# A change to a kernel

A Trainium2 kernel in raw Bass. Each change is traced through the code before it is run; then its result is given, and at the end why.

## The inputs

From the reference program:

~~~python
kernel_name = 'mk_gnn_resnorm_d4_gnn_r16_a76f2f'
~~~

The reference program's inputs, by name, type and shape:

~~~text
x: float32 [6250, 256]
src: int32 [100000]
dst: int32 [100000]
edge_attr_128: float32 [100000, 128]
edge_weight: float32 [100000]
L0_gnn_W: float32 [256, 256]
L0_gnn_b: float32 [256]
L1_gnn_W1: float32 [256, 256]
L1_gnn_b1: float32 [256]
L1_gnn_W2: float32 [256, 256]
L1_gnn_b2: float32 [256]
L1_gnn_eps: float32 []
L1_gnn_gamma: float32 [256]
L1_gnn_beta: float32 [256]
L2_gnn_eps: float32 [1]
L2_gnn_W1: float32 [256, 256]
L2_gnn_b1: float32 [256]
L2_gnn_g1: float32 [256]
L2_gnn_be1: float32 [256]
L2_gnn_W2: float32 [256, 256]
L2_gnn_b2: float32 [256]
L2_gnn_g2: float32 [256]
L2_gnn_be2: float32 [256]
L3_gnn_w_W: float32 [256, 256]
L3_gnn_w_b: float32 [256]
L3_gnn_ew_W: float32 [128, 256]
L3_gnn_ew_b: float32 [256]
L3_gnn_a_W: float32 [768, 1]
L3_gnn_a_b: float32 [1]
~~~

## The kernel

This version passes the check below. Parts that the changes do not touch are left out, as marked.

~~~python
from contextlib import ExitStack
import concourse.bass as bass
from concourse import mybir
P = 128
ALU = mybir.AluOpType
ACT = mybir.ActivationFunctionType
F32 = mybir.dt.float32
I32 = mybir.dt.int32
BF16 = mybir.dt.bfloat16
F32R = mybir.dt.float32r
U8 = mybir.dt.uint8
AX_X = mybir.AxisListType.X
N_NODES = 6250
N_EDGES = 100000
D = 256
D_EDGE = 128
KC = D // P
T = -(-N_NODES // P)
LAST = N_NODES - (T - 1) * P
NPAD = T * P
COLS = 784
EP = N_EDGES // COLS
TAIL = N_EDGES - EP * COLS
EVEN = EP // 16 * 16
SLOPE = 0.2
LN_EPS = 1e-5
BN_EPS = 1e-5
G = 8
RG = 4
R = G * RG
BIN = 16
FULL = BIN * P
SLOTS = T * BIN
SUMS = SLOTS + T
GROUPS = SLOTS // G
# ... lines 36 to 38 left out
ITERS = -(-MOST_SLOTS // R)
SLOTS3 = ITERS * R
GROUPS3 = SLOTS3 // G
RG3 = 5
R3 = G * RG3
HALF = G // 2
FRONT = P
# ... lines 46 to 50 left out
UC = 7
CH = SLOTS // UC
CB = T // UC
RS = 3
WS = 2 * D
RINGS = (RS, RS, RG, RG3)
# ... lines 57 to 76 left out
HW = D + 1
SB = 4
NB = -(-T // SB)
NJ = -(-T // 2)
JOB_LAG = 3
JOBS_INSIDE = ITERS - JOB_LAG
assert RG3 > JOB_LAG and ITERS % RG3 == 1 and ITERS > 2 * RG3
assert T % 2 and all((2 * j + 3) * BIN + 2 * j + 2 <= R * (j + JOB_LAG) for j in range(JOBS_INSIDE))
assert JOBS_INSIDE == ROUNDS - 1 == NJ - 2
# ... lines 86 to 91 stand in the diff
    if not isinstance(n, int) or n > 0:
        eng.wait_ge(sem, n)
def rounds(eng, n, body, first=True):
    if first:
        body(0)
# ... lines 97 to 105 left out
def staggered(eng, ahead, behind):
    def body(b, q, nt):
# ... lines 108 to 112 left out
def in_job(j):
    return 1 if isinstance(j, int) and j == NJ - 1 else 2
# ... lines 115 to 117 left out
def all_jobs(eng, body):
    body(0)
    with eng.Fori(1, NJ - 1) as j:
        body(j)
    body(NJ - 1)
# ... lines 123 to 127 left out
def group_of(r, k):
    return r * RG + (k + 2)
def bin_of(r, k):
    return r * 2 + (1 + k // 2)
def sums_until(layer, r, k):
    return r * (2 * BIN + 2) + (layer * SUMS + (BIN + 1) * (1 + k // 2) + (k % 2) * (G + 1))
# ... lines 134 to 141 stand in the diff
    return b, u * RG + k
def edge_rounds(eng, edge_round):
# ... lines 144 to 160 left out
def each_batch(body, first=0, end=NB):
    for b in range(first, end):
        body(b, b % 2, min(SB, T - b * SB))
def gnn_program(nc, a, out):
    with ExitStack() as ctx:
        def sb(name, shape, dt=F32):
            return ctx.enter_context(nc.sbuf_tensor(name, shape, dt))
        table = [nc.dram_tensor(f"table{i}", [NPAD, w], F32).ap() for i, w in enumerate((WS, WS, D, HW))]
        rec_src = nc.dram_tensor("rec_src", [LIST + SPARE, 4], F32).ap()
        rec_dst = nc.dram_tensor("rec_dst", [LIST + SPARE, 2], F32).ap()
        def two_names(name, shape):
            with nc.sbuf_tensor(name, shape, F32) as whole:
                pass
            return whole, sb(name + "_parts", shape, F32R)
        X = sb("X", [P, T, D])
        ACC = sb("ACC", [P, T * D])
        ZT, ZT_parts = two_names("ZT", [P, T * HW])
        meta_src = sb("meta_src", [P, SLOTS, 4])
# ... lines 179 to 186 stand in the diff
        donor = sb("donor", [P, 2, 52], U8)
        W = sb("W", [P, 2 * KC, D])
        bc = sb("bc", [P, 3, D])
        ewW = sb("ewW", [P, D])
        xT, xT_parts = two_names("xT", [P, 2, KC, SB * P])
        z1 = sb("z1", [P, SB * D])
        ident = sb("ident", [P, P])
        iota = sb("iota", [P, P])
        ones = sb("ones", [P, P])
        before = sb("before", [P, P])
# ... lines 197 to 200 left out
        small = sb("small", [P, 6, T])
# ... lines 202 to 218 left out
        acc3 = ACC[:, :].rearrange("p (t w) -> p t w", w=D)
# ... lines 220 to 265 left out
        slot_no = reset
# ... lines 267 to 274 left out
        cols = att[:, :, :].rearrange("p i g -> p (i g)")
        bins = corr[:, :, :].rearrange("p i g -> p (i g)")
# ... lines 277 to 282 left out
        unit_rows = [ZT[:, 0:(UC + 1) * P * f].rearrange("p (c e f) -> p c e f", e=P, f=f) for f in (4, 2)]
# ... lines 284 to 297 left out
        left = z1[:, D:3 * D].rearrange("p (i d) -> p i d", i=2)
        split_rows = flat_dst[:, 400:400 + 2 * WS].rearrange("p (i w) -> p i w", w=WS)
# ... lines 300 to 308 stand in the diff
        def norms(n):
            o = 160 + (2 * SB * 12 if n == 2 else 0)
            return cslot[:, o:o + 2 * SB * 12].rearrange("p (q j s) -> p q j s", q=2, j=SB)
# ... lines 312 to 325 left out
        def slot_sum(j):
            return ps[:, j // 2, (j % 2) * D:(j % 2 + 1) * D]
        def list_home(n, c):
            return (7 if c == UC else c), 0
        def list_3(c, i):
            n = min(P, SLOTS3 - c * P)
# ... lines 332 to 334 left out
        def att_bank(q):
# ... lines 336 to 350 stand in the diff
        sem = {n: ctx.enter_context(nc.semaphore(n)) for n in names.split()}
        gathered = [ctx.enter_context(nc.semaphore(f"gathered{i}")) for i in range(RG3)]
        scattered = [ctx.enter_context(nc.semaphore(f"scattered{i}")) for i in range(SG)]
        ln_var = [ctx.enter_context(nc.semaphore(f"ln_var{i}")) for i in range(5)]
        ln_ready = [ctx.enter_context(nc.semaphore(f"ln_ready{i}")) for i in range(5)]
# ... lines 356 to 361 stand in the diff
        WEIGHTS = [80, 160, 192, 256]
# ... lines 363 to 369 left out
        KEYS_IN = 6 * 16
# ... lines 371 to 377 stand in the diff
        def split_home(j):
            return split_last[j - (NJ - 2)] if isinstance(j, int) and j >= NJ - 2 else split_rows
        def ring_slots_3(e):
# ... lines 381 to 387 stand in the diff
            if isinstance(b, int):
                o = b * SB * HW + k * min(SB, T - b * SB) * P
                return ZT[:, o:o + n]
            return ZT[:, bass.ds(b * (SB * HW) + k * (SB * P), n)]
# ... lines 392 to 394 left out
        def own_tiles(eng, which, at, most=T - 1):
            _, found = nc.values_load_multi_w_load_instructions(
                tile_at[0:1, which, at], engines=(eng,), min_val=0, max_val=most,
                skip_runtime_bounds_check_because="a place holds one of T tiles")
# ... lines 399 to 401 left out
        def place(view, j, i):
            t = j * 2 + i
            one = slice(t, t + 1) if isinstance(t, int) else bass.ds(t, 1)
            return view[:, one, :].rearrange("p o d -> p (o d)")
        def pair(flat, j):
            return flat[:, 2 * j * D:(2 * j + in_job(j)) * D] if isinstance(j, int) else flat[:, bass.ds(j * (2 * D), 2 * D)]
# ... lines 408 to 416 left out
        def _(sp):
# ... lines 418 to 465 left out
                             split_rows[:, 0:n, :]).then_inc(sem["table_in"], 16)
            load_attr(0, 0, AR, 1)
            sp.wait_ge(sem["pool_set"], 1)
# ... lines 469 to 485 left out
            sp.wait_ge(sem["pay_set"], 8)
            whole = FRONT + EP * COLS
# ... lines 488 to 495 left out
            def store_parts(j):
                found = own_tiles(mybir.EngineType.SP, 0, places(j))
                sp.wait_ge(sem["parts_ready"], j + 1)
                for i, t in enumerate(found):
                    sp.dma_start(table[1][bass.ds(t * P, P), :], split_home(j)[:, i, :]).then_inc(sem["table_in"], 16)
            def store_x(layer, which):
                def body(j):
                    found = own_tiles(mybir.EngineType.SP, which, places(j))
# ... lines 504 to 520 stand in the diff
                found = own_tiles(mybir.EngineType.SP, 0, nodes_of(b, nt))
                wait(sp, sem["h_step"], b + 1)
                for j, t in enumerate(found):
                    at = b * SB + j
                    one = slice(at, at + 1) if isinstance(at, int) else bass.ds(at, 1)
                    sp.dma_start(table[3][bass.ds(t * P, P), :],
                                 ht[:, one, :].rearrange("p o w -> p (o w)")).then_inc(sem["table_in"], 16)
            batches(sp, store_h)
            def store_out(j):
                found = own_tiles(mybir.EngineType.SP, 0, places(j), T - 1 if in_job(j) == 1 else T - 2)
                sp.wait_ge(sem["rows_done"], j + (ROWS[3] + 1))
# ... lines 532 to 539 left out
        def _(pool):
            pool.memset(ones[:, :], 1.0).then_inc(sem["consts"], 1)
            pool.memset(ident[:, :], 0.0).then_inc(sem["consts"], 1)
            pool.memset(token[:, :], 0.0).then_inc(sem["consts"], 1)
            pool.iota(iota[:, :], [[1, P]], base=0, channel_multiplier=0,
                      allow_small_or_imprecise_dtypes=True).then_inc(sem["consts"], 1)
            pool.iota(slot_no[:, :], [[1, SLOTS3]], base=0, channel_multiplier=0,
                      allow_small_or_imprecise_dtypes=True).then_inc(sem["consts"], 1)
            pool.iota(lane_no[:, :], [[0, 1]], base=0, channel_multiplier=1,
                      allow_small_or_imprecise_dtypes=True).then_inc(sem["consts"], 1)
            pool.wait_ge(sem["consts"], 6)
# ... lines 551 to 559 left out
            pool.memset(X[:, T - 1, :], 0.0).then_inc(sem["pool_set"], 1)
            pool.memset(steps[:, :, :, 0], 0.0).then_inc(sem["pool_set"], 1)
# ... lines 562 to 564 left out
                                       ALU.is_equal).then_inc(sem["marked"], 1)
            pool.wait_ge(sem["bucket_ready"], 1)
# ... lines 567 to 596 left out
                        pool.wait_ge(sem["pay_set"], 3 if c == 0 else 6)
# ... lines 598 to 610 left out
                    pool.wait_ge(sem["summed"], last * G + G + (last * G + G) // BIN)
# ... lines 612 to 637 left out
            def gather(layer):
                width = HW if layer == 3 else D
                ids = meta[layer]
                pool.wait_ge(sem["table_in"], TABLE_IN[layer])
                wait(pool, sem["summed"], layer * SUMS)
                groups = RINGS[layer]
                depth = groups * G
                def slot(s):
                    if layer < 2:
                        return ring_parts[:, ring_place(layer, s // G) * G + s % G, :].bitcast(I32)
                    return (ring, ring_3)[layer - 2][:, s % depth, 0:width]
                rows = table[layer].bitcast(I32) if layer < 2 else table[layer]
                for s in range(SLOTS3 if layer == 3 else SLOTS):
                    if layer < 2 and s % CH == 0:
# ... lines 652 to 657 stand in the diff
                        pool.wait_ge(sem["h_step"], NB + (RING_TILE + s) // SB - OWN_FIRST_BATCH + 1)
# ... lines 659 to 664 stand in the diff
            pool.wait_ge(sem["fill_in"], FILL_IN)
            scatter_src(0, COLS)
# ... lines 667 to 674 left out
                pool.wait_ge(scattered[k], 16 * COLS // SG)
            fetch_list(0, rec_src)
# ... lines 677 to 682 stand in the diff
            gather(3)
        @block.scalar
        def _(act):
            def copy_pay(columns):
                for f, row in ((2, weight_row), (0, key[1]), (1, key[0])):
                    nc.scalar.copy(pay_src[:, columns, f], row[:, columns]).then_inc(sem["pay_set"], 1)
            def copy_list(f):
                nc.scalar.copy(pay_dst[:, :, f], key[f]).then_inc(sem["pay_set"], 1)
            def count_marks(b):
                act.wait_ge(sem["marked"], b - MARKED + 1)
                nc.scalar.activation(mask[:, b, :], mask[:, b, :], ACT.Copy,
                                     accum_out=small[:, 0, b:b + 1]).then_inc(sem["counted"], 1)
            def own_marks(b0, b1):
                for n in range(b0, b1):
                    nc.scalar.activation(below_out, bucket, ACT.Abs, scale=-1.0, bias=iota[:, n:n + 1]).then_inc(sem["act_may"], 1)
                    act.wait_ge(sem["act_may"], (n - MARKED_END) * 2 + 1)
                    nc.scalar.activation(mask[:, n, :], below_out, ACT.Relu, scale=-1.0, bias=ones[:, 0:1],
                                         accum_out=small[:, 0, n:n + 1]).then_inc(sem["act_may"], 1)
                    act.wait_ge(sem["act_may"], (n - MARKED_END) * 2 + 2)
# ... lines 702 to 713 left out
                ins.then_inc(sem["step_ready"], 1)
            act.wait_ge(sem["consts"], 6)
            act.wait_ge(sem["bucket_ready"], 1)
            own_marks(MARKED_END, MARKED_END + 3)
            act.wait_ge(sem["src_in"], SRC_IN)
# ... lines 719 to 724 left out
            act.wait_ge(sem["wT_psum"], 1)
            act.wait_ge(sem["weights_in"], WEIGHTS[0])
            nc.scalar.copy(W[:, KC:2 * KC, :], ps[:, 6, :].rearrange("p (k d) -> p k d", k=KC)).then_inc(sem["wT_ready"], 1)
# ... lines 728 to 735 left out
            act.wait_ge(sem["marked"], MARKED_END - MARKED + 1)
# ... lines 737 to 747 left out
                act.wait_ge(sem["xT_psum"], j + 1)
# ... lines 749 to 753 left out
                wait(act, sem["table_in"], j * 16)
# ... lines 755 to 775 left out
                            act.wait_ge(sem["bucket_ready"], 2)
# ... lines 777 to 788 left out
                act.wait_ge(sem["table_in"], TABLE_IN[0])
# ... lines 790 to 800 left out
                    act.sem_inc(sem["act_may"], 1)
# ... lines 802 to 804 left out
                    ins.then_inc(sem["rows_done"], 1)
                    if layer == 0:
                        act.wait_ge(sem["table_in"], j * (2 * 16) + TABLE_IN[0])
                        act.sem_inc(sem["act_may"], 1)
# ... lines 809 to 813 left out
                    act.wait_ge(sem["rows_done"], j + (ROWS[layer] + 1))
                    act.sem_inc(sem["act_may"], 1)
                    nc.scalar.activation(pair(ACC, j), ones[:, 0:1].to_broadcast([P, in_job(j) * D]), ACT.Copy,
                                         scale=0.0).then_inc(sem["acc_zeroed"], 1)
# ... lines 818 to 820 left out
                act.wait_ge(sem["xT_psum"], j + (XB[layer] + 1))
# ... lines 822 to 831 left out
            act.wait_ge(sem["tile_ready"], 2)
# ... lines 833 to 868 left out
                wait(act, sem["summed"], sums_until(2, r, k - 1))
# ... lines 870 to 877 left out
                act.sem_inc(sem["act_may"], 1)
# ... lines 879 to 896 left out
                act.sem_inc(sem["act_may"], 1)
# ... lines 898 to 924 left out
                act.sem_inc(sem["act_may"], 1)
# ... lines 926 to 931 left out
                ins.then_inc(sem["rows_done"], 1)
            def node_columns(b, q, nt):
                wait(act, sem["xT_psum"], b + (XB[3] + 1))
# ... lines 935 to 968 left out
                wait(act, sem["summed"], g * G + (3 * SUMS - G))
# ... lines 970 to 974 left out
                act.wait_ge(sem["scale_ready"], j + 1)
                act.sem_inc(sem["act_may"], 1)
# ... lines 977 to 979 left out
                ins.then_inc(sem["acc_scaled"], 1)
# ... lines 981 to 983 left out
                act.sem_inc(sem["act_may"], 1)
# ... lines 985 to 988 left out
                ins.then_inc(sem["rows_done"], 1)
# ... lines 990 to 1020 left out
        def _(pe):
# ... lines 1022 to 1033 left out
                nc.tensor.transpose(ps[0:T, 7, 200:200 + P], row_key, ident[:, :]).then_inc(sem["endT_psum"], 1)
                pe.wait_ge(sem["keys_compared"], n + 1)
                nc.tensor.matmul(ps[0:T, 7, 140:143], later, cols[0:T, 0:3], start=True, stop=True)
                nc.tensor.matmul(ps[0:T, 7, 143:145], giving, cols[0:T, 3:5], start=True, stop=True).then_inc(sem["start_psum"], 1)
                pe.wait_ge(sem["place_known"], n + 1)
                nc.tensor.matmul(ps[0:T, 7, 146:147], giving, cols[0:T, 20:21], start=True, stop=True).then_inc(sem["chain_psum"], 1)
                pe.wait_ge(sem["placed"], n + 1)
# ... lines 1041 to 1044 left out
                                 stop=True).then_inc(sem["place_psum"], 1)
# ... lines 1046 to 1059 left out
                pe.wait_ge(sem["offsets_3"], 1)
# ... lines 1061 to 1086 left out
            mm.then_inc(sem["wT_psum"], 1)
            pe.wait_ge(sem["wT_ready"], 1)
# ... lines 1089 to 1094 left out
                mm.then_inc(sem["xT_psum"], 1)
# ... lines 1096 to 1148 left out
            pe.wait_ge(sem["pool_set"], 1)
# ... lines 1150 to 1157 left out
            pe.wait_ge(sem["tables_ready"], 2)
# ... lines 1159 to 1161 left out
            def add_parts(o, chosen, parts):
                for i, part in enumerate(parts):
                    mm = nc.tensor.matmul(o, chosen, part, start=(i == 0), stop=(i == len(parts) - 1))
                return mm
            def slot_sums(layer, r, k):
                g, n = group_of(r, k), sums_until(layer, r, k)
                first = 1 if k % 2 == 0 else 0
                wait(pe, *ring_filled(layer, r, k))
                wait(pe, sem["sel_ready"], g + (layer * GROUPS + 1))
                if first:
                    wait(pe, sem["cross_ready"], bin_of(r, k) + (layer * T + 1))
                    wait(pe, sem["added"], n - BIN)
                    add_parts(cross_sum, sel_x_parts[:, :] if layer < 2 else sel_x[:, :], ring_slot(layer, r, k, 0)).then_inc(sem["summed"], 1)
                for j in range(G):
# ... lines 1176 to 1181 stand in the diff
                for j in range(G):
                    if j % HALF == 0:
                        wait(pe, sem["sel_ready"], g * 2 + (3 * GROUPS + 1 + j // HALF))
                    n = g * G + (3 * SUMS + j)
                    if j % 2 == 0:
                        wait(pe, sem["added"], n - G + min(2, G - j))
                    nc.tensor.matmul(slot_sum(j), sel[:, q, j, :], ring_3[:, ring_slots_3(e), 0:D][:, j, :],
                                     start=True, stop=True).then_inc(sem["summed"], 1)
# ... lines 1190 to 1197 left out
                wait(pe, sem["job_in"], JB[layer] + j + 1)
# ... lines 1199 to 1203 left out
                mm.then_inc(sem["xT_psum"], 1)
# ... lines 1205 to 1232 left out
                        pe.wait_ge(sem["bias_split"], 1)
# ... lines 1234 to 1268 left out
                pe.wait_ge(sem["past_ready"], 1)
# ... lines 1270 to 1293 left out
                pe.wait_ge(sem["rows_done"], b + (ROWS[2] + 1))
# ... lines 1295 to 1299 left out
                mm.then_inc(sem["xT_psum"], 1)
# ... lines 1301 to 1355 left out
        def _(dve):
            chain = {"dve_chain": 0, "branch_chain": 0}
            linked = ["dve_chain"]
            def link(ins):
                n = linked[0]
                chain[n] += 1
                ins.then_inc(sem[n], 1)
                dve.wait_ge(sem[n], chain[n])
# ... lines 1364 to 1368 left out
            dve.wait_ge(sem["consts"], 6)
# ... lines 1370 to 1376 left out
            dve.wait_ge(sem["src_in"], SRC_IN)
            def tile_row(n, which):
                link(v.tensor_scalar(ibuf, key[which], 7, None, ALU.arith_shift_right))
                v.tensor_copy(bucket, ibuf).then_inc(sem["bucket_ready"], 1)
                dve.wait_ge(sem["bucket_ready"], n + 1)
# ... lines 1382 to 1442 left out
            def order_tiles(n):
                order_rows(n)
                dve.wait_ge(sem["endT_psum"], n + 1)
# ... lines 1446 to 1453 left out
                v.tensor_scalar(later, row_key[0:T, :], col_of(KEY), None, ALU.is_gt).then_inc(sem["keys_compared"], 1)
# ... lines 1455 to 1528 left out
                mine, at = small[0:CH, 3, 0:UC], small[0:CH, 3, UC:2 * UC]
# ... lines 1530 to 1537 left out
                v.tensor_copy(unit_at[0:T, n * (UC + 1) + UC:(n + 1) * (UC + 1)], bins[0:T, 6:7]).then_inc(sem["units_known"], 1)
# ... lines 1539 to 1542 left out
                link(v.tensor_scalar(table_at[n][:, 0:25 * BIN], halves[0][0], float(P), None, ALU.mult))
                v.tensor_scalar(table_at[n][:, 25 * BIN:SLOTS], halves[1][0], float(P), None, ALU.mult).then_inc(sem["tables_ready"], 1)
                dve.wait_ge(sem["tables_ready"], n + 1)
            def bin_lanes():
                whole = cols[:, 38:39].bitcast(I32)
# ... lines 1548 to 1553 stand in the diff
            def order_slots_3():
                link(v.tensor_scalar(one_hot_3, slot_no[0:T, :], endT[0:T, 0, 0:1], None, ALU.is_ge))
                v.scalar_tensor_tensor(one_hot_3, slot_no[0:T, :], endT[0:T, 0, 1:2], one_hot_3, ALU.is_lt,
                                       ALU.mult).then_inc(sem["offsets_3"], 1)
                at = unit_at[:, 2 * (UC + 1):]
# ... lines 1559 to 1567 left out
            def take_list(n):
# ... lines 1569 to 1573 left out
                for c in range(UC):
                    dve.wait_ge(sem["list_psum"], n * (UC + 1) + c + 2)
                    bank, at = list_home(n, c)
                    found = ps[:, bank, at:at + fields * CH].rearrange("p (f s) -> p f s", f=fields)
                    slots = slice(c * CH, (c + 1) * CH)
# ... lines 1579 to 1582 left out
                    v.tensor_scalar(into[:, slots, 0].bitcast(I32), found[:, 0, :], float(N_NODES - 1), None, ALU.min)
                    if n == 0:
                        v.tensor_copy(into[:, slots, 2], found[:, 2, :])
                        v.tensor_copy(into[:, slots, 3], found[:, 3, :])
# ... lines 1587 to 1592 stand in the diff
                    slots = slice(c * P, c * P + n)
                    dve.wait_ge(sem["list_psum"], 2 * (UC + 1) + c + 1)
                    v.tensor_scalar(meta_dst[:, slots, 0].bitcast(I32), list_3(c, 0), float(N_NODES - 1), None, ALU.min)
# ... lines 1596 to 1601 stand in the diff
                h = SLOTS3 // 2
                for j in range(2):
                    ins = v.tensor_scalar(tile_src[:, j * h:(j + 1) * h], ps[:, 2 + j, 0:h], float(T - 1), float(D), ALU.min, ALU.mult)
                ins.then_inc(sem["tile_ready"], 1)
# ... lines 1606 to 1613 left out
            def rank_src(i, s):
                n = i * RB + s
                def step(k, ins):
                    ins.then_inc(sem["rank_step"], 1)
                    dve.wait_ge(sem["rank_step"], n * RSTEPS + k)
# ... lines 1619 to 1673 left out
            dve.wait_ge(sem["table_in"], TABLE_IN[0])
# ... lines 1675 to 1683 left out
                linked[0] = "dve_chain"
            order_tiles(1)
# ... lines 1686 to 1691 stand in the diff
                    wait(dve, sem["scaled"], g)
                else:
                    wait(dve, sem["summed"], sums_until(layer, r, k - 1))
                into, done = (other, "one_ready") if layer == 2 else (sel_parts[:, k % 2, :, :], "sel_ready")
                v.tensor_tensor(into, node_no.rearrange("p (o e) -> p o e", o=1).to_broadcast([P, G, P]),
                                m[:, bass.ds(g * G, G), 1:2].to_broadcast([P, G, P]), ALU.is_equal).then_inc(sem[done], 1)
# ... lines 1698 to 1706 left out
            def registers(tiles, at, n):
                _, found = nc.values_load_multi_w_load_instructions(
# ... lines 1709 to 1740 left out
            def aggregate_all(layer, during):
# ... lines 1742 to 1744 left out
                dve.wait_ge(sem["added"], (layer + 1) * SUMS)
            def norm_steps(name, per_batch):
                done = [0]
                def step(b, ins):
                    done[0] += 1
                    ins.then_inc(sem[name], 1)
                    wait(dve, sem[name], b * per_batch + ((done[0] - 1) % per_batch + 1))
# ... lines 1752 to 1788 stand in the diff
                for i, x in enumerate(rows):
                    ins = v.tensor_tensor(split_home(j)[:, i, D:WS], x, split_home(j)[:, i, 0:D], ALU.subtract)
                ins.then_inc(sem["parts_ready"], 1)
            def add_own(layer, which):
                def body(j):
                    rows = x_rows(own_tiles(mybir.EngineType.DVE, which, places(j)))
                    eps = col[:, EPS1 + layer - 1:EPS1 + layer]
                    for i, x in enumerate(rows):
                        ins = v.scalar_tensor_tensor(place(acc3, j, i), x, eps, place(acc3, j, i), ALU.mult, ALU.add)
                    ins.then_inc(sem["job_in"], 1)
                return body
            def sums_1(j):
                rows = x_rows(own_tiles(mybir.EngineType.DVE, 1, places(j)))
                mine = [place(acc3, j, i) for i in range(len(rows))]
                dve.wait_ge(sem["y_psum"], j + (YB[1] + 1))
                for i, x in enumerate(rows):
# ... lines 1805 to 1829 stand in the diff
                add_own(1, 1)(j)
            def second_quarter_1(j):
                if not isinstance(j, int) or j > 0:
                    scales_1(j - 1)
            def column_stats(j):
# ... lines 1835 to 1837 left out
                for m in range(KC):
                    at = stats[0][:, m, j, :] if isinstance(j, int) else \
                        stats[0][:, m, bass.ds(j, 1), :].rearrange("p o s -> p (o s)")
                    v.bn_stats(at, pair_column(j, m)[:, 0:n]).then_inc(sem["bn_in"], 1)
# ... lines 1842 to 1846 left out
            scales_0(NJ - 1)
# ... lines 1848 to 1853 stand in the diff
            link(v.tensor_copy(bias16[0:1, 0, :], b2_term[0:1, :]))
# ... lines 1855 to 1858 left out
            v.tensor_copy(bias16[64:65, 0, :], b2_left[64:65, :]).then_inc(sem["bias_split"], 1)
            dve.wait_ge(sem["acc_zeroed"], NJ)
# ... lines 1861 to 1878 left out
            for which, (g, be) in enumerate(((G1, BE1), (G2, BE2))):
# ... lines 1880 to 1889 left out
                dve.wait_ge(sem["bn_in"], (NJ + which * NB) * KC)
# ... lines 1891 to 1894 left out
                link(v.reciprocal(mv[:, :, 4], mv[:, :, 3]))
                link(v.tensor_tensor(mv[:, :, 5], mv[:, :, 4], col[:, g:g + 2], ALU.mult))
# ... lines 1897 to 1903 stand in the diff
                for j, x in enumerate(rows):
# ... lines 1905 to 1913 stand in the diff
                    t = b * SB + j
                    ins = v.scalar_tensor_tensor(out[:, j, :], tile_of(ht[:, :, 0:D], b, j), 1.0, bc[:, vector, :],
# ... lines 1916 to 2013 left out
            def weights_of(j):
                _, found = nc.values_load_multi_w_load_instructions(
                    end_at[0:1, places(j)], engines=(mybir.EngineType.DVE,), min_val=0,
                    max_val=SLOTS3, skip_runtime_bounds_check_because="a tile ends at a slot")
# ... lines 2018 to 2036 stand in the diff
                for k in range(RG):
# ... lines 2038 to 2082 left out
~~~

## The check

Each version is built for the chip and then run in the instruction-level simulator with its race detector on. The run must end, and the outputs must be finite and agree with the reference within bounds. A version can fail by a data race, a semaphore race, a deadlock, NaN or inf, wrong values, a read of memory that it has not written, or a refusal by the build. The simulator fills memory that was never written with NaN and refuses most reads of bytes that still belong to an earlier tile.

## Change 1, to the kernel above

~~~diff
--- before.py
+++ after.py
@@ -86,6 +86,17 @@
 assert EP == P - 1 and 0 < TAIL < COLS and TAIL % EC == 0 and SB * (NB - 1) + 1 == T and NB % 2 and DITERS * SC * SG == COLS
 assert COLS % RN == RN // 2 and ES % 2 == 0 and ES % AR == 0 and RB % 2 == 0
 assert NJ == SITERS
+ROW_BINS = [range(4, T - 2, 3), range(4, T - 2, 3), [4 + 5 * i // 2 for i in range(18)]]
+ROW_CHUNK = 32
+ROW_PARTS = P // ROW_CHUNK
+ROW_AHEAD = 10
+ROW_PACE = 9
+PARTS_AT = 92
+STORES_AT = 170
+def row_slot(b):
+    return b * BIN + 2 * (b // CB + 1)
+ROW_SLOTS = [[row_slot(b) for b in bins] for bins in ROW_BINS] + [[]]
+assert UC == BIN // 2 - 1 and all(s % BIN and s < SLOTS for slots in ROW_SLOTS for s in slots)
 RING_TILE = T - R3
 OWN_FIRST_BATCH = RING_TILE // SB
 def wait(eng, sem, n):
@@ -134,8 +145,12 @@
 def all_rounds_3(eng, body):
     for i in range(ITERS):
         body(i, i // RG3, i % RG3)
-def ring_uses(layer, n):
-    return sum(len(range(n, GROUPS, RINGS[i])) for i in range(layer) if n < RINGS[i])
+def gathers_in(layer, g):
+    return sum(s not in ROW_SLOTS[layer] for s in range(g * G, g * G + G))
+def gathers_until(layer, g):
+    n = g % RINGS[layer]
+    before = sum(gathers_in(i, h) for i in range(layer) if n < RINGS[i] for h in range(n, GROUPS, RINGS[i]))
+    return before + sum(gathers_in(layer, h) for h in range(n, g + 1, RINGS[layer]))
 def ring_place(layer, g):
     return (g + 1) % RS if layer < 2 else g % RG
 def ring_group_3(b, u, k):
@@ -179,8 +194,8 @@
         meta_dst = sb("meta_dst", [P, SLOTS3, 2])
         tile_src = sb("tile_src", [P, SUMS + 1], I32)
         tile_dst = sb("tile_dst", [P, SUMS + 1], I32)
-        reset = sb("reset", [P, SLOTS3])
-        cslot = sb("cslot", [P, SLOTS3])
+        reset, reset_parts = two_names("reset", [P, SLOTS3])
+        cslot, cslot_parts = two_names("cslot", [P, SLOTS3])
         sel_x, sel_x_parts = two_names("sel_x", [P, P])
         unit_at = sb("unit_at", [P, 2 * (UC + 1) + UC], I32)
         unit_tile = sb("unit_tile", [P, UC])
@@ -300,9 +315,20 @@
         attrT = xT[:, :, :, :].rearrange("p q k n -> p (q k) n")
         first_xT = z1[:, 0:2 * D].rearrange("p (k n) -> p k n", k=KC)
         meta = [meta_src, meta_dst, meta_src, meta_dst]
+        row_sum = [ewW[:, n * P:(n + 1) * P] for n in range(2)]
+        row_ids = [rows.bitcast(I32) for rows in row_sum]
         value_3 = tile_dst[:, 0:SLOTS3].bitcast(F32)
         bin_tile = [tile[:, 0:SUMS].rearrange("p (b i) -> p b i", i=BIN + 1) for tile in (tile_src, tile_dst)]
         table_at = [flat_dst[:, 400:400 + SUMS], z1[:, 128:128 + SUMS]]
+        def row_home(layer, q, whole=cslot, other_whole=reset):
+            if layer < 2:
+                return (whole, other_whole)[q][:, 0:4 * (P + 4)].rearrange("p (i d) -> p i d", i=4)[:, :, 0:P]
+            return ZT[:, q * (D + 1):(q + 1) * (D + 1)]
+        def row_operand(layer, q):
+            if layer < 2:
+                home = row_home(layer, q, cslot_parts, reset_parts)
+                return [home[:, 0:2, :], home[:, 2:4, :]]
+            return [row_home(layer, q)[:, 0:D]]
         def job_norms(n):
             o = 24 if n == 2 else 0
             return ends[:, 1, :, :].rearrange("p i t -> p (i t)")[:, o:o + 24].rearrange("p (j s) -> p j s", j=2)
@@ -336,15 +362,15 @@
             return psf[:, (4 + 2 * q) * 512:(4 + 2 * q) * 512 + G * P]
         names = """units_known list_in list_psum listed cross_ready lanes_ready chain_psum
           bin_psum bins_ready offset_psum order_known branch_chain past_psum split_chain scat2_ready token2 edge_part split_ready w_ready weighed one_ready
-          keys_compared start_psum placed place_psum place_known offsets_3 src_in pool_set bucket_ready marked step_ready rank_step pay_set tables_ready bias_split job_in job_w job_step0 job_step3 acc_zeroed
+          keys_compared start_psum placed place_psum place_known offsets_3 src_in pool_set bucket_ready marked step_ready rank_step pay_set tables_ready bias_split job_in acc_zeroed
           scaled mask_part run_done prefix_out ew_psum lin_ready consts
           ident_ready zeroed keys_in x_in fill_in table_in stored weights_in
           cols_in dve_chain counted prefix record_ready ends_ready
-          endT_psum past_ready tile_ready wT_psum wT_ready xT_psum
+          row_known endT_psum past_ready tile_ready wT_psum wT_ready xT_psum
           xT_sbuf z_psum z_sbuf y_psum y_used attrT_psum attrT_sbuf ez_psum pay_ready
           sel_ready summed added eps_ready
           parts_hi parts_ready
-          ln_step2 ln_step3 job_step1a job_step1b job_step1c job_step0b job_step3b stats_may act_may rows_done scale_ready acc_scaled bn_in
+          stats_may act_may rows_done scale_ready acc_scaled bn_in
           bn_var bn_sqrt bn_scale bn_applied back_psum back_used s1_ready h_step h_relu c_psum
           c_ready ev_ready ne_ready mask_logit t_psum max_ready bias_ready
           corr_ready probT_ready p_psum"""
@@ -356,6 +382,7 @@
         ln_sqrt = [ctx.enter_context(nc.semaphore(f"ln_sqrt{i}")) for i in range(5)]
         fetched = [ctx.enter_context(nc.semaphore(f"fetched{i}")) for i in range(UC + 1)]
         scattered2 = [ctx.enter_context(nc.semaphore(f"scattered2_{i}")) for i in range(SG)]
+        rows_in = [[ctx.enter_context(nc.semaphore(f"rows_in{i}_{q}")) for q in range(2)] for i in range(3)]
         attr_in = [ctx.enter_context(nc.semaphore(f"attr_in{i}")) for i in range(AR)]
         TABLE_IN = [16 * (NJ + T * i) for i in range(4)]
         ROWS = [0, NJ, 2 * NJ, 2 * NJ + NB]
@@ -371,7 +398,12 @@
         FILL_IN = 4 * 16
         def ring_filled(layer, r, k):
             g, n = group_of(r, k), RINGS[layer]
-            return gathered[g % n], 16 * G * (ring_uses(layer, g % n) + g // n + 1)
+            return gathered[g % n], 16 * gathers_until(layer, g)
+        def rows_landed(layer, s):
+            at = ROW_SLOTS[layer].index(s)
+            return rows_in[layer][at % 2], 16 * P * (at // 2 + 1)
+        def row_slot_summed(layer, s):
+            return layer * SUMS + s + s // BIN + 2
         def ring_slot(layer, r, k, j):
             s = ring_place(layer, group_of(r, k)) * G + j
             return [ring_parts[:, s, 0:D], ring_parts[:, s, D:WS]] if layer < 2 else [ring[:, s, 0:D]]
@@ -381,7 +413,7 @@
             return slice(e % RG3 * G, (e % RG3 + 1) * G)
         def ring_filled_3(b, e):
             n = e % RG3
-            return gathered[n], b * (RG * 16 * G) + 16 * G * (ring_uses(3, n) + e // RG3 + 1)
+            return gathered[n], 16 * gathers_until(3, b * (RG3 * RG) + e)
         def tiles(view, b, nt):
             return view[:, b * SB:b * SB + nt] if isinstance(b, int) else view[:, bass.ds(b * SB, nt)]
         def zt(b, k, n):
@@ -504,17 +536,51 @@
                     sp.wait_ge(sem["rows_done"], j + (ROWS[layer - 1] + 1))
                     for t in found:
                         sp.dma_start(table[layer][bass.ds(t * P, P), :], X[:, bass.ds(t, 1), :].rearrange("p o d -> p (o d)")).then_inc(sem["table_in"], 16)
-                all_jobs(sp, body)
+                return body
             sp.wait_ge(sem["pay_ready"], ESTEPS)
             load_weights(a["L1_gnn_W1"], a["L1_gnn_W2"], (a["L1_gnn_b2"], a["L1_gnn_gamma"], a["L1_gnn_beta"]))
             sp.wait_ge(sem["tile_ready"], 2)
-            store_parts(0)
-            with sp.Fori(1, NJ - 2) as j:
-                store_parts(j)
-            store_parts(NJ - 2)
-            store_parts(NJ - 1)
-            store_x(2, 1)
+            def row_chunk(layer, at, part):
+                s, q = ROW_SLOTS[layer][at], at % 2
+                if part == 0 and at < 2:
+                    sp.wait_ge(sem["table_in"], TABLE_IN[layer])
+                    sp.wait_ge(sem["row_known"], layer + 1)
+                    if layer == 1:
+                        sp.wait_ge(sem["bias_split"], 1)
+                    if layer == 2:
+                        sp.wait_ge(sem["summed"], 2 * SUMS)
+                if part == 0 and at >= 2:
+                    sp.wait_ge(sem["summed"], row_slot_summed(layer, ROW_SLOTS[layer][at - 2]))
+                width = WS if layer < 2 else D
+                _, found = nc.values_load_multi_w_load_instructions(
+                    row_ids[layer % 2][s % CH:s % CH + 1, part * ROW_CHUNK:(part + 1) * ROW_CHUNK],
+                    engines=(mybir.EngineType.SP,), min_val=0, max_val=(N_NODES - 1) * width,
+                    skip_runtime_bounds_check_because="a list names one of N_NODES nodes")
+                flat = table[layer].rearrange("n d -> (n d)")
+                for i, first in enumerate(found):
+                    e = part * ROW_CHUNK + i
+                    if layer < 2:
+                        row = flat[bass.ds(first, WS)].rearrange("(a i d) -> a i d", a=1, i=4)
+                        sp.dma_start(row_home(layer, q)[e:e + 1, :, :], row).then_inc(rows_in[layer][q], 16)
+                    else:
+                        row = flat[bass.ds(first, D + 1)].rearrange("(a d) -> a d", a=1)
+                        sp.dma_start(row_home(layer, q)[e:e + 1, :], row).then_inc(rows_in[layer][q], 16)
+            def chunks_among(layer, store, first):
+                j = 0
+                for at, s in enumerate(ROW_SLOTS[layer]):
+                    for part in range(ROW_PARTS):
+                        begins = s - ROW_AHEAD - (ROW_PARTS - part) * ROW_PACE
+                        while store is not None and j < NJ and first + j * R <= begins:
+                            store(j)
+                            j += 1
+                        row_chunk(layer, at, part)
+                if store is not None:
+                    for j in range(j, NJ):
+                        store(j)
+            chunks_among(0, store_parts, PARTS_AT)
+            chunks_among(1, store_x(2, 1), STORES_AT)
             load_weights(a["L2_gnn_W1"], a["L2_gnn_W2"], ())
+            chunks_among(2, None, 0)
             sp.wait_ge(sem["z_psum"], ZB["2b"])
             load_weights(a["L3_gnn_w_W"], None, (a["L3_gnn_w_b"], aw[0:D], aw[D:2 * D]))
             def store_h(b, q, nt):
@@ -652,6 +718,7 @@
                         pool.wait_ge(sem["listed"], layer * UC + s // CH + 1)
                     if layer < 2 and s % G == 0 and s < depth and ring_place(layer, s // G) == 0:
                         pool.wait_ge(sem["list_psum"], (layer + 1) * (UC + 1))
+                        pool.wait_ge(sem["row_known"], layer + 1)
                     if layer == 3 and s == 0:
                         pool.wait_ge(sem["listed"], 3 * UC)
                     if layer == 3 and s < depth and (s == 0 or (RING_TILE + s) % SB == 0):
@@ -659,6 +726,8 @@
                     if s >= depth:
                         used = s - depth
                         pool.wait_ge(sem["summed"], layer * SUMS + (used + 1 if layer == 3 else used + used // BIN + 2))
+                    if s in ROW_SLOTS[layer]:
+                        continue
                     pool.indirect_dma_start(
                         slot(s), None, rows,
                         bass.IndirectOffsetOnAxis(ap=ids[:, s, 0:1].bitcast(I32), axis=0)).then_inc(gathered[s // G % groups], 16)
@@ -677,6 +746,9 @@
             gather(0)
             fetch_list(1, rec_dst)
             gather(1)
+            pool.wait_ge(sem["summed"], 2 * SUMS)
+            pool.iota(slot_no[:, :], [[1, SLOTS3]], base=0, channel_multiplier=0,
+                      allow_small_or_imprecise_dtypes=True).then_inc(sem["consts"], 1)
             gather(2)
             fetch_list_3()
             split_last_bias()
@@ -1176,6 +1248,12 @@
                     if j % 2 == 0:
                         wait(pe, sem["added"], n + j - (G - 2))
                     chosen = (sel_parts if layer < 2 else sel)[:, k % 2, j, :]
+                    if g * G + j in ROW_SLOTS[layer]:
+                        pe.wait_ge(*rows_landed(layer, g * G + j))
+                        q = ROW_SLOTS[layer].index(g * G + j) % 2
+                        o = slot_sum(j).rearrange("p (i d) -> p i d", i=2) if layer < 2 else slot_sum(j)
+                        add_parts(o, chosen, row_operand(layer, q)).then_inc(sem["summed"], 1)
+                        continue
                     add_parts(slot_sum(j), chosen, ring_slot(layer, r, k, j)).then_inc(sem["summed"], 1)
             def slot_sums_3(g, q, b, e):
                 wait(pe, *ring_filled_3(b, e))
@@ -1548,6 +1626,8 @@
                 link(v.tensor_copy(whole, lane_no[:, :]))
                 link(v.tensor_scalar(whole, whole, BIN - 1, None, ALU.bitwise_and))
                 link(v.tensor_copy(cols[:, 34:35], whole))
+                link(v.tensor_scalar(whole, whole, 1, None, ALU.arith_shift_right))
+                link(v.tensor_copy(cols[:, 39:40], whole))
                 link(v.tensor_scalar(cols[:, 35:36], cols[:, 34:35], 0.0, None, ALU.is_equal))
                 link(v.tensor_scalar(cols[:, 36:37], cols[:, 34:35], float(P), None, ALU.mult))
                 link(v.tensor_scalar(cols[:, 37:38], lane_no[:, :], float(P), None, ALU.mult))
@@ -1587,6 +1667,19 @@
                     v.tensor_tensor(into[:, slots, 1], found[:, 1, :], table_at[n][:, slots], ALU.subtract).then_inc(sem["listed"], 1)
                 dve.wait_ge(sem["listed"], (n + 1) * UC)
                 link(v.tensor_scalar(lane_x[n], into[:, 0:SLOTS:BIN, 1], -float(P), None, ALU.add))
+            def list_row_slots(n):
+                chosen = cols[0:CH, 0:UC]
+                if n == 0:
+                    link(v.tensor_scalar(chosen, iota[0:CH, 1:UC + 1], cols[0:CH, 39:40], None, ALU.is_equal))
+                mine = row_sum[n][0:CH, :]
+                for c in range(UC):
+                    names = unit_rows[n][0:CH, c, :, 0]
+                    link(v.tensor_scalar(mine, names, chosen[:, 0:1], None, ALU.mult) if c == 0 else
+                         v.scalar_tensor_tensor(mine, names, chosen[:, c:c + 1], mine, ALU.mult, ALU.add))
+                v.tensor_scalar(row_ids[n][0:CH, :], mine, float(N_NODES - 1), float(WS), ALU.min,
+                                ALU.mult).then_inc(sem["row_known"], 1)
+            def halve_row_slots():
+                v.tensor_scalar(row_ids[0][0:CH, :], row_ids[0][0:CH, :], D / WS, None, ALU.mult).then_inc(sem["row_known"], 1)
             def take_list_3():
                 for c in range(UC):
                     n = min(P, SLOTS3 - c * P)
@@ -1596,6 +1689,7 @@
                     v.tensor_copy(meta_dst[:, slots, 1], list_3(c, 1))
                     v.tensor_copy(value_3[:, slots], list_3(c, 2)).then_inc(sem["listed"], 1)
                 dve.wait_ge(sem["listed"], 3 * UC)
+                dve.wait_ge(sem["consts"], 7)
                 v.tensor_scalar(past_3, slot_no[0:T, :], endT[0:T, 0, 1:2], None, ALU.is_ge).then_inc(sem["past_ready"], 1)
             def slot_tiles_3():
                 dve.wait_ge(sem["past_psum"], 1)
@@ -1686,6 +1780,7 @@
             dve.wait_ge(sem["x_in"], 48)
             link(v.memset(ACC[:, :], 0.0))
             take_list(0)
+            list_row_slots(0)
             def select(layer, r, k):
                 g, m = group_of(r, k), meta[layer]
                 if layer == 2:
@@ -1752,37 +1847,34 @@
                 return step
             def pass_on():
                 dve.sem_inc(sem["stats_may"], 1)
-            def row_stats(n, step, b, s, rows):
+            def row_stats(n, b, s, rows):
                 pass_on()
                 for j, row in enumerate(rows):
                     ins = v.bn_stats(s[:, j, 0:6], row)
-                step(b, ins)
+                link(ins)
                 pass_on()
                 for j in range(len(rows)):
                     ins = v.bn_aggr(s[:, j, 6:8], s[:, j, 0:6])
-                step(b, ins)
+                link(ins)
                 nt = len(rows)
                 v.tensor_scalar(s[:, 0:nt, 8], s[:, 0:nt, 7], LN_EPS, None, ALU.add).then_inc(ln_var[n], 1)
-            def one_over(n, step, b, s, nt, free):
+            def one_over(n, b, s, nt, free):
                 wait(dve, ln_sqrt[n], b + 1)
                 wait(dve, sem["rows_done"], free)
-                step(b, v.reciprocal(s[:, 0:nt, 10], s[:, 0:nt, 9]))
+                link(v.reciprocal(s[:, 0:nt, 10], s[:, 0:nt, 9]))
                 v.scalar_tensor_tensor(s[:, 0:nt, 11], s[:, 0:nt, 6], -1.0, s[:, 0:nt, 10], ALU.mult, ALU.mult).then_inc(ln_ready[n], 1)
             def tile_of(view, b, j):
                 t = b * SB + j
                 one = slice(t, t + 1) if isinstance(t, int) else bass.ds(t, 1)
                 return view[:, one, :].rearrange("p o d -> p (o d)")
-            step0, step0b = norm_steps("job_step0", 3), norm_steps("job_step0b", 1)
-            step1a, step1b, step1c = norm_steps("job_step1a", 2), norm_steps("job_step1b", 6), norm_steps("job_step1c", 1)
-            step3, step3b = norm_steps("job_step3", 4), norm_steps("job_step3b", 1)
             def rows_0(j):
                 rows = x_rows(own_tiles(mybir.EngineType.DVE, 0, places(j)))
                 for i, x in enumerate(rows):
                     ins = v.tensor_tensor(place(acc3, j, i), place(acc3, j, i), x, ALU.add)
-                step0(j, ins)
-                row_stats(0, step0, j, job_norms(0), [place(acc3, j, i) for i in range(len(rows))])
+                link(ins)
+                row_stats(0, j, job_norms(0), [place(acc3, j, i) for i in range(len(rows))])
             def scales_0(j):
-                one_over(0, step0b, j, job_norms(0), in_job(j), j + ROWS[0])
+                one_over(0, j, job_norms(0), in_job(j), j + ROWS[0])
             def parts_0(j):
                 rows = x_rows(own_tiles(mybir.EngineType.DVE, 0, places(j)))
                 dve.wait_ge(sem["parts_hi"], j + (NJ + 1))
@@ -1805,25 +1897,25 @@
                     ins = v.tensor_tensor(mine[i], y_pair(j, i), x, ALU.add)
                 ins.then_inc(sem["y_used"], 1)
                 dve.wait_ge(sem["y_used"], j + (YB[1] + 1))
-                row_stats(1, step1a, j, job_norms(1), mine)
+                row_stats(1, j, job_norms(1), mine)
             def rows_1(j):
                 rows = x_rows(own_tiles(mybir.EngineType.DVE, 1, places(j)))
                 mine = [place(acc3, j, i) for i in range(len(rows))]
                 s = job_norms(1)
                 dve.wait_ge(ln_sqrt[1], j + 1)
-                step1b(j, v.reciprocal(s[:, 0:len(rows), 10], s[:, 0:len(rows), 9]))
+                link(v.reciprocal(s[:, 0:len(rows), 10], s[:, 0:len(rows), 9]))
                 for i, row in enumerate(mine):
                     ins = v.scalar_tensor_tensor(row, row, s[:, i, 6:7], bc[:, 1, :], ALU.subtract, ALU.mult)
-                step1b(j, ins)
+                link(ins)
                 for i, row in enumerate(mine):
                     ins = v.scalar_tensor_tensor(row, row, s[:, i, 10:11], bc[:, 2, :], ALU.mult, ALU.add)
-                step1b(j, ins)
+                link(ins)
                 for i, row in enumerate(mine):
                     ins = v.scalar_tensor_tensor(row, row, 0.0, rows[i], ALU.max, ALU.add)
-                step1b(j, ins)
-                row_stats(2, step1b, j, job_norms(2), mine)
+                link(ins)
+                row_stats(2, j, job_norms(2), mine)
             def scales_1(j):
-                one_over(2, step1c, j, job_norms(2), in_job(j), j + ROWS[1])
+                one_over(2, j, job_norms(2), in_job(j), j + ROWS[1])
             def first_quarter_1(j):
                 if not isinstance(j, int) or j > 0:
                     rows_1(j - 1)
@@ -1848,6 +1940,8 @@
             parts_0(NJ - 2)
             parts_0(NJ - 1)
             take_list(1)
+            list_row_slots(1)
+            halve_row_slots()
             dve.wait_ge(sem["weights_in"], WEIGHTS[1])
             link(v.memset(bias16[:, 0, :], 0.0))
             link(v.tensor_copy(b2_term, bc[:, 0, :]))
@@ -1897,7 +1991,6 @@
                 link(v.tensor_tensor(mv[:, :, 7], mv[:, :, 0], mv[:, :, 5], ALU.mult))
                 v.tensor_tensor(mv[:, :, 6], col[:, be:be + 2], mv[:, :, 7], ALU.subtract).then_inc(sem["bn_scale"], 1)
                 dve.wait_ge(sem["bn_scale"], which + 1)
-            back_step, back_last = norm_steps("ln_step2", 2), norm_steps("ln_step3", 1)
             def back(b, q, nt):
                 rows = x_rows(own_tiles(mybir.EngineType.DVE, 0, nodes_of(b, nt)))
                 wait(dve, sem["back_psum"], b + 1)
@@ -1905,9 +1998,9 @@
                     ins = v.tensor_tensor(tile_of(acc3, b, j), ps[:, 2 * q + j // 2, (j % 2) * D:(j % 2 + 1) * D], x, ALU.add)
                 ins.then_inc(sem["back_used"], 1)
                 wait(dve, sem["back_used"], b + 1)
-                row_stats(3, back_step, b, norms(3)[:, q], [tile_of(acc3, b, j) for j in range(nt)])
+                row_stats(3, b, norms(3)[:, q], [tile_of(acc3, b, j) for j in range(nt)])
             def rows_2(b, q, nt):
-                one_over(3, back_last, b, norms(3)[:, q], nt, b + (ROWS[2] - 1))
+                one_over(3, b, norms(3)[:, q], nt, b + (ROWS[2] - 1))
             h_step = norm_steps("h_step", 1)
             def products(b, nt, out, vector, total):
                 for j in range(nt):
@@ -2018,19 +2111,18 @@
                 wait(dve, sem["acc_scaled"], j)
                 for i, e in enumerate(found):
                     ins = v.tensor_copy(small[:, 2, i:i + 1], wsum[:, bass.ds(e, 1)])
-                weight_step(j, ins)
+                link(ins)
                 n = in_job(j)
-                weight_step(j, v.tensor_scalar(small[:, 0, 0:n], small[:, 2, 0:n], 1e-30, None, ALU.max))
+                link(v.tensor_scalar(small[:, 0, 0:n], small[:, 2, 0:n], 1e-30, None, ALU.max))
                 v.reciprocal(small[:, 1, 0:n], small[:, 0, 0:n]).then_inc(sem["scale_ready"], 1)
             def rows_3(j):
                 dve.wait_ge(sem["acc_scaled"], j + 1)
                 rows = pair(Xf, j)
-                step3(j, v.scalar_tensor_tensor(rows, rows, SLOPE, rows, ALU.mult, ALU.max))
-                step3(j, v.tensor_tensor(rows, rows, pair(ACC, j), ALU.add))
-                row_stats(4, step3, j, job_norms(4), [place(X, j, i) for i in range(in_job(j))])
+                link(v.scalar_tensor_tensor(rows, rows, SLOPE, rows, ALU.mult, ALU.max))
+                link(v.tensor_tensor(rows, rows, pair(ACC, j), ALU.add))
+                row_stats(4, j, job_norms(4), [place(X, j, i) for i in range(in_job(j))])
             def scales_3(j):
-                one_over(4, step3b, j, job_norms(4), in_job(j), j + ROWS[3])
-            weight_step = norm_steps("job_w", 2)
+                one_over(4, j, job_norms(4), in_job(j), j + ROWS[3])
             def attend_round(i, b, u):
                 last = isinstance(i, int) and i == ITERS - 1
                 inside = not isinstance(i, int) or i >= JOB_LAG
~~~

### Trace

1. The hunks, in order.
- Constants: `ROW_BINS`, `ROW_SLOTS`, `PARTS_AT`, `STORES_AT`.
- `ring_uses` becomes `gathers_in`/`gathers_until`.
- `reset` and `cslot` get F32R second names.
- Views: `row_sum`/`row_ids` on `ewW`, `row_home`/`row_operand` on `cslot`, `reset`, `ZT`.
- Semaphores: ten step names leave; `row_known` and six `rows_in` arrive.
- `ring_filled`, `ring_filled_3`, `rows_landed`, `row_slot_summed`.
- SP: row-by-row DMAs interleaved with `store_parts` and `store_x`.
- Pool: a `row_known` wait, skipped gathers, a second `iota` of `slot_no`.
- PE: a row-slot branch.
- DVE: `cols` 39, `list_row_slots`, `halve_row_slots`, a `consts` 7 wait, and `link` in place of the step functions.

2. Slots. T=49, CB=7, CH=112. Layers 0 and 1 use bins 4, 7, ..., 46 (15 bins); layer 2 uses 4, 6, 9, ..., 46 (18 bins). `row_slot(4)`=66, `row_slot(7)`=116, `row_slot(46)`=750. No s is a multiple of 16, so `cross_sum`, which reads slot 0 of a bin, still reads a gathered ring slot.

3. Does a row of `row_ids` hold the right chunk? Slot 66 is partition 66 of chunk 0: 66&15=2, shifted right gives 1, and `iota[0:CH, 1:UC+1]` starts at 1, so column 0 is chosen. Slot 750 is chunk 6, partition 78: 78&15=14, giving 7, column 6. The sum keeps one name, at most 6249 after the min, times 512 = 3199488, exact below 2^24. Halving gives a multiple of 256, exact for layer 2. Each link orders a read after its write. The names are unit rows that the PE had transposed before `list_psum`.

4. Could the unit rows be overwritten before DVE reads them? Unit rows take 8*128*4=4096 words of ZT, the size of one ring place of 8 slots by 512 words. The gather into place 0 now also waits `row_known >= layer+1`, which comes after that read. DVE reaches it straight after `take_list`, with no new wait on a later gather. Closed both ways.

5. Gather counts. Group 8 (slots 64 to 71) issues seven gathers. `gathers_until` sums earlier uses of `g % RINGS[layer]` plus those up to g, so the PE asks exactly for what Pool incremented. For layer 3, b*20+e has the same residue modulo 5 as e, and 4*b+e//5 equals the old count. `all_rounds_3` passes Python integers. In layers 0 to 2 the old `gathered[g % n]` was a list index, so the group number on PE was an integer already; the new `range` and membership test are legal there.

6. Row semaphores. at=0 and at=2 share q=0. The target is 2048*(at//2+1); the largest in layer 2 is 9*2048=18432. Chunk 0 of at=2 (slot 10*16+2*2=164) waits for `row_slot_summed` of 66: 66+4+2=72. The PE's increments through slot 66 are 67 slots and 5 cross sums, 72. The PE had waited for all 2048 before that matmul, so two slots never share a partial count and no row is overwritten while read. The Trainium skill's DMA page warns about exactly that sharing of a semaphore by transfers in flight.

7. Changes of layer. Layer 1 waits for TABLE_IN[1]=16*74=1184, which needs every `store_parts` and so every layer 0 sum; `bias_split` is waited too. Layer 2 waits `summed` 2*SUMS before writing ZT columns 0 to 513. `row_known` reaches 1, 2, 3, from DVE alone. Halving rewrites `row_ids[0]` after layer 0's `added`, which implies the PE's wait on `rows_in` and hence SP's register loads.

8. Bounds and operands. Layer 2 reads 257 words from at most 6249*256 in a table of 6272*256: inside, with the extra word in a stored row and never multiplied. Layers 0 and 1 write four runs of 128 at step 132, 528 columns of a tensor `SLOTS3` wide, which is above 784. The moving operand is [P,2,128] F32R, the stationary one F32R, the output [P,2,128], 1 KiB inside one bank. Layer 2 is F32 on F32. The DMAs cast nothing.

9. Can SP hold PE up for ever? A store j precedes only chunks with s-10-9*(4-part) >= 92+32j, so s>=111+32j; row slots make that at least 114+32j. Round r holds slots 32r+16 to 32r+47, so that slot is in round j+3 or later. The asserts give 23 jobs inside 24 rounds, so job j runs in round j+1. j=0: the store stands before part 3 of slot 116, whose sum is in round 3. j=10: slots from 434 on, round 13, job in round 11. For `store_x`, s>=189+32j, round j+5, while `rows_1(j)` and `scales_1(j)` run one job later. The final stores follow all chunks. In reverse, ACT's job j waits for store j-1; the part-0 chunks before it have s<106+32j and wait for a slot at least 96 earlier, below 10+32j, already summed. No cycle shows.

10. `slot_no`. Rows overwrite `reset` in layers 0 and 1. Pool rewrites it after `summed` 2*SUMS, and DVE waits `consts` 7 before `past_3`. All initial waits ask for 6, so the seventh cannot meet one early. `norms(2)` and `norms(3)` use `cslot` 160 to 351; layer 2 rows live in ZT, so no overlap in time is printed. Other hidden views of `cslot`, `reset` and `ewW` cannot be settled.

11. `link` for `step`. Both wait right after the instruction, so each read-after-write keeps its wait. A static count would break under a DVE `Fori`. `all_rounds_3` is static, and layers 0 and 1 follow step 5 if their rounds are static on DVE as they are on PE. The caller of `back` is left out; `each_batch` is static, while `batches` is not printed. This remains open, without a printed line that makes it fail.

12. Register loads of 32 values on SP cover 4 chunks per slot; the limit is not printed. Semaphores fall by three (ten out, seven in).

13. Weighing: counts, reuse and schedule all close. The riskiest new access is the row DMA into `row_home`, closed by `sp.wait_ge(sem["summed"], row_slot_summed(...))` and the PE's `rows_landed` wait. What remains rests on hidden lines (the loop around `back`, other views of the reused buffers). The forecast is a pass.

Verdict before the run: it passes the check (chance of passing: 70 in 100).

### Result

The version read memory that it had not written, or went out of bounds.

~~~text
RuntimeError: Attempt to read data for sbuf tensor cslot_parts (id: 17) accessed memory that's potentially conflicting with
  - cslot (line 187, 
~~~

## Trying a fix

The message refuses a read of `cslot_parts` because its bytes may still belong to `cslot`; "line 187" follows `cslot`, and the text is cut there. `two_names` gives one place an F32 and an F32R name. In layers 0 and 1 `row_chunk` calls `row_home(layer, q)`, whose defaults `cslot` and `reset` receive the rows. `row_operand` passes `cslot_parts` and `reset_parts`, so the row-slot matmul reads through a name that wrote nothing. Those defaults, added by the change, set this off; q=1 repeats the slip with `reset`. Step 8 checked dtypes, not names. The repair must write through the read name without a cast: F32 into F32R on the SP queue would be one. `gather` shows the form: `ring_parts` and `table[layer]` both as I32. Layer 2 uses `ZT` on both sides.

~~~diff
--- before.py
+++ after.py
@@ -321,5 +321,5 @@
         bin_tile = [tile[:, 0:SUMS].rearrange("p (b i) -> p b i", i=BIN + 1) for tile in (tile_src, tile_dst)]
         table_at = [flat_dst[:, 400:400 + SUMS], z1[:, 128:128 + SUMS]]
-        def row_home(layer, q, whole=cslot, other_whole=reset):
+        def row_home(layer, q, whole=cslot_parts[:, :].bitcast(I32), other_whole=reset_parts[:, :].bitcast(I32)):
             if layer < 2:
                 return (whole, other_whole)[q][:, 0:4 * (P + 4)].rearrange("p (i d) -> p i d", i=4)[:, :, 0:P]
@@ -557,5 +557,6 @@
                     engines=(mybir.EngineType.SP,), min_val=0, max_val=(N_NODES - 1) * width,
                     skip_runtime_bounds_check_because="a list names one of N_NODES nodes")
-                flat = table[layer].rearrange("n d -> (n d)")
+                rows = table[layer].bitcast(I32) if layer < 2 else table[layer]
+                flat = rows.rearrange("n d -> (n d)")
                 for i, first in enumerate(found):
                     e = part * ROW_CHUNK + i
~~~

The row DMAs now write the names that the matmul reads, for both homes, with I32 on each side and so no cast. Addresses, counts and waits stay as they were. `slot_no` is rewritten whole through `reset` before its later read, and the printed `norms` steps write each `cslot` field before reading it. The risks are a check that also covers the four-column gaps between runs, and left-out readers of `cslot` or `reset`. A pass is more likely than not. Chance of passing: 66 in 100.

The patched version passed the check.

The run confirms the naming fault; the `reset` half was never tested alone. The patch gives up no overlap and adds no order: the rows move to the same bytes, so it only quiets the check, and it was not run on a chip. The forecast's "write each `cslot` field before reading it" reaches past the print: `one_over` reads field 9 after `ln_sqrt`, and that field's writer is left out.

## Why change 1 failed

The deciding rule comes from the check: most reads of bytes that still belong to another tile are refused, this matmul's among them, and a wait for `rows_landed` orders the access but changes no owner. Before the change each buffer was one tensor, with `slot_no` only another Python name for `reset`, so no read of it could meet a second tensor at the same bytes. On the printed code a chip would find the same values at the same place.

The trace in hindsight. Step 8 is where the check was missed. Its sentences "The moving operand is [P,2,128] F32R, the stationary one F32R" and "The DMAs cast nothing" are true, but they do not test the name under which the bytes had been written. Step 1 had listed the "F32R second names", and no later step followed them from writer to reader. It was assumed that one address makes one tensor.

The kernel before the change already showed the guarded form: `slot(s)` gives the gather `ring_parts[...].bitcast(I32)`, and `ring_slot` reads `ring_parts`. The patched version does the same for the row buffers.

Step 13 put the remaining risk on hidden lines, although the fault was in printed ones. Its claim that the row DMA into `row_home` was closed by two semaphore waits covered only ordering. The counts in steps 5, 6 and 9 are not contradicted by the message.

To carry over. When a change lays a second tensor over the bytes of a buffer, check for each read that its bytes were last written through the same tensor, by whatever view; for a DMA on a queue that cannot cast, a same-width bitcast can give both sides one dtype. A semaphore wait does not settle this for the checker.
